# MLP phase of the local layers: the accumulation loop of the second projection on the tensor engine, and the placement of the layer-norm steps within a chunk on the vector engine

A Trainium2 kernel in raw Bass, reviewed for correctness before it was run.

## The reference

~~~python
import numpy as np
import jax
import jax.numpy as jnp
def _softmax(x, axis=-1):
    return jax.nn.softmax(x, axis=axis)
def _gelu(x):
    return jax.nn.gelu(x, approximate=True)
def _silu(x):
    return jax.nn.silu(x)
def _sigmoid(x):
    return jax.nn.sigmoid(x)
def _layernorm(x, axis=-1, eps=1e-05):
    m = jnp.mean(x, axis=axis, keepdims=True)
    v = jnp.var(x, axis=axis, keepdims=True)
    return (x - m) / jnp.sqrt(v + eps)
def _scatter_add(tgt, idx, src, axis=0):
    return tgt.at[idx].add(src)
def _segment_sum(src, seg, n):
    return jax.ops.segment_sum(src, seg, n)
kernel_name = 'mk_prb_d1_jaxref_r4_29a738'
def setup_inputs(seed: int=0):
    np.random.seed(seed)
    _w = jnp.asarray
    def _L0_attn_setup():
        import jax, jax.numpy as jnp
        import numpy as np
        import math
        B, T, E, H = (4, 512, 256, 16)
        D = E // H
        rng = jax.random.key(seed)
        k1, k2, k3, k4, k5 = jax.random.split(rng, 5)
        scale_w = 1.0 / math.sqrt(E)
        return {'query': jax.random.normal(k1, (B, T, E), jnp.float32), 'key': jax.random.normal(k2, (B, T, E), jnp.float32), 'value': jax.random.normal(k3, (B, T, E), jnp.float32), 'in_proj_weight': jax.random.normal(k4, (3 * E, E), jnp.float32) * scale_w, 'out_proj_weight': jax.random.normal(k5, (E, E), jnp.float32) * scale_w}
    _L0_attn_in = _L0_attn_setup()
    def _L0_ffn_setup():
        import jax, jax.numpy as jnp
        import numpy as np
        DIM = 256
        DEPTH = 2
        HEADS = 8
        DIM_HEAD = 64
        WINDOW = 128
        INNER = HEADS * DIM_HEAD
        HID = int(DIM * 4 * 2 / 3)
        B, N = (2, 2048)
        QK_SCALE = 8.0
        def shift_token(t):
            t1, t2 = jnp.split(t, 2, axis=-1)
            t2 = jnp.pad(t2, ((0, 0), (1, 0), (0, 0)))[:, :-1]
            return jnp.concatenate([t1, t2], axis=-1)
        def l2norm(t):
            return t / jnp.clip(jnp.linalg.norm(t, axis=-1, keepdims=True), 1e-12)
        def rotate_half(x):
            x1, x2 = jnp.split(x, 2, axis=-1)
            return jnp.concatenate([-x2, x1], axis=-1)
        def rotary_xpos(q, k):
            n = q.shape[-2]
            half_idx = jnp.arange(0, DIM_HEAD, 2, dtype=jnp.float32)
            inv_freq = 1.0 / 10000.0 ** (half_idx / DIM_HEAD)
            t = jnp.arange(n, dtype=jnp.float32)
            freqs = t[:, None] * inv_freq[None, :]
            freqs = jnp.concatenate([freqs, freqs], axis=-1)
            base = (half_idx + 0.4 * DIM_HEAD) / (1.4 * DIM_HEAD)
            power = (t - n // 2) / float(WINDOW // 2)
            scale = base[None, :] ** power[:, None]
            scale = jnp.concatenate([scale, scale], axis=-1)
            cos, sin = (jnp.cos(freqs), jnp.sin(freqs))
            q = q * cos * scale + rotate_half(q) * sin * scale
            k = k * cos / scale + rotate_half(k) * sin / scale
            return (q, k)
        def local_attention(q, k, v):
            b, h, n, d = q.shape
            w = n // WINDOW
            bq = q.reshape(b, h, w, WINDOW, d) * QK_SCALE
            bk = k.reshape(b, h, w, WINDOW, d)
            bv = v.reshape(b, h, w, WINDOW, d)
            def look_around(t):
                p = jnp.pad(t, ((0, 0), (0, 0), (1, 0), (0, 0), (0, 0)))
                return jnp.concatenate([p[:, :, :w], p[:, :, 1:]], axis=3)
            bk, bv = (look_around(bk), look_around(bv))
            bt = jnp.arange(n).reshape(w, WINDOW)
            btp = jnp.pad(bt, ((1, 0), (0, 0)), constant_values=-1)
            btk = jnp.concatenate([btp[:w], btp[1:]], axis=1)
            sim = jnp.einsum('bhwid,bhwjd->bhwij', bq, bk)
            i = bt[:, :, None]
            j = btk[:, None, :]
            mask = (i < j) | (i > j + WINDOW) | (j == -1)
            sim = jnp.where(mask, -jnp.finfo(sim.dtype).max, sim)
            attn = jax.nn.softmax(sim, axis=-1)
            out = jnp.einsum('bhwij,bhwjd->bhwid', attn, bv)
            return out.reshape(b, h, n, d)
        def _layer(x, wqkv, qs, ksc, wo, lg, lb, w1, b1, w2, b2):
            b, n, _ = x.shape
            h = shift_token(x)
            qkv = h @ wqkv
            q, k, v = jnp.split(qkv, 3, axis=-1)
            to_heads = lambda t: t.reshape(b, n, HEADS, DIM_HEAD).transpose(0, 2, 1, 3)
            q, k, v = (to_heads(q), to_heads(k), to_heads(v))
            q = l2norm(q) * qs
            k = l2norm(k) * ksc
            q, k = rotary_xpos(q, k)
            o = local_attention(q, k, v)
            o = o.transpose(0, 2, 1, 3).reshape(b, n, INNER)
            x = x + o @ wo
            h = shift_token(x)
            mu = h.mean(-1, keepdims=True)
            var = h.var(-1, keepdims=True)
            h = (h - mu) / jnp.sqrt(var + 1e-05) * lg + lb
            h = h @ w1 + b1
            a, g = jnp.split(h, 2, axis=-1)
            h = a * jax.nn.gelu(g, approximate=False)
            x = x + h @ w2 + b2
            return x
        key = jax.random.key(seed)
        ks = jax.random.split(key, 6)
        return {'x': jax.random.normal(ks[0], (B, N, DIM), jnp.float32), 'wqkv': jax.random.normal(ks[1], (DEPTH, DIM, 3 * INNER), jnp.float32) * 0.02, 'q_scale': jnp.ones((DEPTH, DIM_HEAD), jnp.float32), 'k_scale': jnp.ones((DEPTH, DIM_HEAD), jnp.float32), 'wo': jax.random.normal(ks[2], (DEPTH, INNER, DIM), jnp.float32) * 0.02, 'ln_g': jnp.ones((DEPTH, DIM), jnp.float32), 'ln_b': jnp.zeros((DEPTH, DIM), jnp.float32), 'w1': jax.random.normal(ks[3], (DEPTH, DIM, 2 * HID), jnp.float32) * 0.02, 'b1': jnp.zeros((DEPTH, 2 * HID), jnp.float32), 'w2': jax.random.normal(ks[4], (DEPTH, HID, DIM), jnp.float32) * 0.02, 'b2': jnp.zeros((DEPTH, DIM), jnp.float32)}
    _L0_ffn_in = _L0_ffn_setup()
    _d = {'L0_attn_query': _L0_attn_in['query'], 'L0_attn_key': _L0_attn_in['key'], 'L0_attn_value': _L0_attn_in['value'], 'L0_attn_in_proj_weight': _L0_attn_in['in_proj_weight'], 'L0_attn_out_proj_weight': _L0_attn_in['out_proj_weight'], 'L0_ffn_wqkv': _L0_ffn_in['wqkv'], 'L0_ffn_q_scale': _L0_ffn_in['q_scale'], 'L0_ffn_k_scale': _L0_ffn_in['k_scale'], 'L0_ffn_wo': _L0_ffn_in['wo'], 'L0_ffn_ln_g': _L0_ffn_in['ln_g'], 'L0_ffn_ln_b': _L0_ffn_in['ln_b'], 'L0_ffn_w1': _L0_ffn_in['w1'], 'L0_ffn_b1': _L0_ffn_in['b1'], 'L0_ffn_w2': _L0_ffn_in['w2'], 'L0_ffn_b2': _L0_ffn_in['b2']}
    _x0 = _d['L0_attn_query']
    _d['L0_attn_query'] = jax.random.normal(jax.random.fold_in(jax.random.key(seed), 1), (4, 1024, 256), dtype=_x0.dtype)
    del _x0
    return _d
def reference(L0_attn_query, L0_attn_key, L0_attn_value, L0_attn_in_proj_weight, L0_attn_out_proj_weight, L0_ffn_wqkv, L0_ffn_q_scale, L0_ffn_k_scale, L0_ffn_wo, L0_ffn_ln_g, L0_ffn_ln_b, L0_ffn_w1, L0_ffn_b1, L0_ffn_w2, L0_ffn_b2):
    def _L0_attn_ref(query, key, value, in_proj_weight, out_proj_weight):
        import jax, jax.numpy as jnp
        import numpy as np
        import math
        B, T, E, H = (4, 512, 256, 16)
        D = E // H
        b, t, e = query.shape
        qkv = jnp.einsum('bte,fe->btf', query, in_proj_weight).reshape(b, t, 3, H, D)
        q = jnp.transpose(qkv[:, :, 0], (0, 2, 1, 3))
        k = jnp.transpose(qkv[:, :, 1], (0, 2, 1, 3))
        v = jnp.transpose(qkv[:, :, 2], (0, 2, 1, 3))
        q = q / math.sqrt(D)
        scores = jnp.einsum('bhqd,bhkd->bhqk', q, k)
        pos = jnp.arange(t)
        causal = pos[:, None] >= pos[None, :]
        scores = jnp.where(causal[None, None], scores, jnp.float32(-jnp.inf))
        attn = jax.nn.softmax(scores, axis=-1)
        out = jnp.einsum('bhqk,bhkd->bhqd', attn, v)
        out = jnp.transpose(out, (0, 2, 1, 3)).reshape(b, t, e)
        out = jnp.einsum('bte,fe->btf', out, out_proj_weight)
        return out
    def _L0_ffn_ref(x, wqkv, q_scale, k_scale, wo, ln_g, ln_b, w1, b1, w2, b2):
        import jax, jax.numpy as jnp
        import numpy as np
        DIM = 256
        DEPTH = 2
        HEADS = 8
        DIM_HEAD = 64
        WINDOW = 128
        INNER = HEADS * DIM_HEAD
        HID = int(DIM * 4 * 2 / 3)
        B, N = (2, 2048)
        QK_SCALE = 8.0
        def shift_token(t):
            t1, t2 = jnp.split(t, 2, axis=-1)
            t2 = jnp.pad(t2, ((0, 0), (1, 0), (0, 0)))[:, :-1]
            return jnp.concatenate([t1, t2], axis=-1)
        def l2norm(t):
            return t / jnp.clip(jnp.linalg.norm(t, axis=-1, keepdims=True), 1e-12)
        def rotate_half(x):
            x1, x2 = jnp.split(x, 2, axis=-1)
            return jnp.concatenate([-x2, x1], axis=-1)
        def rotary_xpos(q, k):
            n = q.shape[-2]
            half_idx = jnp.arange(0, DIM_HEAD, 2, dtype=jnp.float32)
            inv_freq = 1.0 / 10000.0 ** (half_idx / DIM_HEAD)
            t = jnp.arange(n, dtype=jnp.float32)
            freqs = t[:, None] * inv_freq[None, :]
            freqs = jnp.concatenate([freqs, freqs], axis=-1)
            base = (half_idx + 0.4 * DIM_HEAD) / (1.4 * DIM_HEAD)
            power = (t - n // 2) / float(WINDOW // 2)
            scale = base[None, :] ** power[:, None]
            scale = jnp.concatenate([scale, scale], axis=-1)
            cos, sin = (jnp.cos(freqs), jnp.sin(freqs))
            q = q * cos * scale + rotate_half(q) * sin * scale
            k = k * cos / scale + rotate_half(k) * sin / scale
            return (q, k)
        def local_attention(q, k, v):
            b, h, n, d = q.shape
            w = n // WINDOW
            bq = q.reshape(b, h, w, WINDOW, d) * QK_SCALE
            bk = k.reshape(b, h, w, WINDOW, d)
            bv = v.reshape(b, h, w, WINDOW, d)
            def look_around(t):
                p = jnp.pad(t, ((0, 0), (0, 0), (1, 0), (0, 0), (0, 0)))
                return jnp.concatenate([p[:, :, :w], p[:, :, 1:]], axis=3)
            bk, bv = (look_around(bk), look_around(bv))
            bt = jnp.arange(n).reshape(w, WINDOW)
            btp = jnp.pad(bt, ((1, 0), (0, 0)), constant_values=-1)
            btk = jnp.concatenate([btp[:w], btp[1:]], axis=1)
            sim = jnp.einsum('bhwid,bhwjd->bhwij', bq, bk)
            i = bt[:, :, None]
            j = btk[:, None, :]
            mask = (i < j) | (i > j + WINDOW) | (j == -1)
            sim = jnp.where(mask, -jnp.finfo(sim.dtype).max, sim)
            attn = jax.nn.softmax(sim, axis=-1)
            out = jnp.einsum('bhwij,bhwjd->bhwid', attn, bv)
            return out.reshape(b, h, n, d)
        def _layer(x, wqkv, qs, ksc, wo, lg, lb, w1, b1, w2, b2):
            b, n, _ = x.shape
            h = shift_token(x)
            qkv = h @ wqkv
            q, k, v = jnp.split(qkv, 3, axis=-1)
            to_heads = lambda t: t.reshape(b, n, HEADS, DIM_HEAD).transpose(0, 2, 1, 3)
            q, k, v = (to_heads(q), to_heads(k), to_heads(v))
            q = l2norm(q) * qs
            k = l2norm(k) * ksc
            q, k = rotary_xpos(q, k)
            o = local_attention(q, k, v)
            o = o.transpose(0, 2, 1, 3).reshape(b, n, INNER)
            x = x + o @ wo
            h = shift_token(x)
            mu = h.mean(-1, keepdims=True)
            var = h.var(-1, keepdims=True)
            h = (h - mu) / jnp.sqrt(var + 1e-05) * lg + lb
            h = h @ w1 + b1
            a, g = jnp.split(h, 2, axis=-1)
            h = a * jax.nn.gelu(g, approximate=False)
            x = x + h @ w2 + b2
            return x
        for l in range(DEPTH):
            x = _layer(x, wqkv[l], q_scale[l], k_scale[l], wo[l], ln_g[l], ln_b[l], w1[l], b1[l], w2[l], b2[l])
        return x
    x = L0_attn_query
    xn = _layernorm(x, axis=-1)
    x = x + _L0_attn_ref(xn, L0_attn_key, L0_attn_value, L0_attn_in_proj_weight, L0_attn_out_proj_weight) + _L0_ffn_ref(xn, L0_ffn_wqkv, L0_ffn_q_scale, L0_ffn_k_scale, L0_ffn_wo, L0_ffn_ln_g, L0_ffn_ln_b, L0_ffn_w1, L0_ffn_b1, L0_ffn_w2, L0_ffn_b2)
    return x
_drawn_inputs = setup_inputs
def setup_inputs(seed=0):
    import zlib
    import numpy as np
    out = dict(_drawn_inputs(seed))
    spreads = {'L0_ffn_q_scale': (1.0, 0.6),
     'L0_ffn_k_scale': (1.0, 0.6),
     'L0_ffn_ln_g': (1.0, 0.6),
     'L0_ffn_ln_b': (0.0, 0.8),
     'L0_ffn_b1': (0.0, 0.8),
     'L0_ffn_b2': (0.0, 0.1)}
    factors = {'L0_ffn_wqkv': 3.395, 'L0_ffn_wo': 3.323}
    for name, (base, spread) in spreads.items():
        noise = np.random.default_rng([zlib.crc32(name.encode()), seed]).standard_normal(out[name].shape)
        drawn = base * np.exp(spread * noise) if base else spread * noise
        out[name] = jnp.asarray(drawn.astype(out[name].dtype))
    for name, factor in factors.items():
        out[name] = (out[name] * factor).astype(out[name].dtype)
    return out
~~~

## The kernel before

This version passed the check below.

Parts that the change does not touch are left out, as marked.

~~~python
from contextlib import ExitStack
import concourse.bass as bass
from concourse import mybir
F32 = mybir.dt.float32
F32R = mybir.dt.float32r
BF16 = mybir.dt.bfloat16
ALU = mybir.AluOpType
ACT = mybir.ActivationFunctionType
AX = mybir.AxisListType
P = 128
B, T, E = 4, 1024, 256
TILES = B * T // P
CHUNK = 512
CT = CHUNK // P
CHUNKS = B * T // CHUNK
KE = E // P
EPS = 1e-5
NEG = -3e38
HC, DC = 16, 16
UNITS = B * HC
KT = T // P
STACK = 4 * DC
KROWS = 96
VW = 32
DEPTH, HL, DL = 2, 8, 64
INNER = HL * DL
HID = 682
HT = 6
HIDP = HT * P
HI, LO = 0, 1
PRODUCTS = ((HI, HI), (HI, LO), (LO, HI))
# ... lines 32 to 39 left out
def build(nc, x, w_in, w_out, w_qkv, w_o, w1, w2, ln_gb, b1, b2, qk_scale, trig, out):
    layer_in = nc.dram_tensor("layer_in", (DEPTH + 1, B, 1 + T, E), F32, kind="Internal").ap()
    layer_mid = nc.dram_tensor("layer_mid", (DEPTH, B, 1 + T, E), F32, kind="Internal").ap()
    q_parts = nc.dram_tensor("q_parts", (UNITS, 2 * DC, T), F32, kind="Internal").ap()
    k_parts = nc.dram_tensor("k_parts", (UNITS, 2 * DC, T), F32, kind="Internal").ap()
    neg_max = nc.dram_tensor("neg_max", (4, 2, T), F32, kind="Internal").ap()
    attn_out = nc.dram_tensor("attn_out", (TILES, P, E), F32, kind="Internal").ap()
    with ExitStack() as top:
        def tensor(ctx, name, shape, dt=F32):
            return ctx.enter_context(nc.sbuf_tensor(name, shape, dt))
        def psum(ctx, name, shape):
            return ctx.enter_context(nc.psum_tensor(name, shape, F32))
        def sem(name):
            return top.enter_context(nc.semaphore(name))
# ... lines 54 to 77 left out
def project(nc, ctx, tensor, psum, sem, x, w_in, w_out, layer_in, layer_mid, q_parts, k_parts,
# ... lines 79 to 112 left out
    DVE_LN = 2 * CT
    with nc.Block() as block:
# ... lines 115 to 131 left out
        def _(sp):
# ... lines 133 to 145 left out
            def store_qk(i, j):
                for m in range(4):
                    dst, h0 = (q_parts, k_parts)[m // 2], i * HC + m % 2 * (HC // 2)
                    for part in (HI, LO):
                        sp.wait_ge((qk_hi, qk_lo)[part], 4 * (2 * i + j) + m + 1)
                        sp.dma_start(dst[bass.ds(h0, HC // 2), part * DC:(part + 1) * DC, j * CHUNK:(j + 1) * CHUNK],
                                     qk[j][:, part, m, :].bitcast(F32)).then_inc(qk_stored[j], 16)
            for j in range(2):
                load_x(0, j)
# ... lines 155 to 256 left out
        def _(pe):
# ... lines 258 to 268 left out
            def project_qk(i, j):
# ... lines 270 to 273 left out
                for m in range(4):
                    products(pe, ps_qk[:, m, :], lambda part, f: win_s[:, part, f, m * P:(m + 1) * P],
                             lambda part, f: xt[j][:, part, f, :], KE).then_inc(qk_made, 1)
            def project_v(i, j):
                c = 2 * i + j
# ... lines 279 to 297 left out
            step(B - 1, 1, last=True)
def products(pe, out, stationary, moving, tiles):
    steps = [(f, a, b) for f in range(tiles) for a, b in PRODUCTS]
    for n, (f, a, b) in enumerate(steps):
        mm = pe.matmul(out, stationary(a, f), moving(b, f), start=n == 0, stop=n == len(steps) - 1)
    return mm
PIECES = [(t, k0, min(CHUNK, (t + 1) * P - k0)) for t in range(KT) for k0 in range(0, (t + 1) * P, CHUNK)]
PIECES_AT = (3, 2, 3, 2, 1, 1, 0, 0)
AHEAD = 2
RING = 4
MAXIMUM_SLOTS = len(PIECES) + 1
SLOTS = MAXIMUM_SLOTS + 2
# ... lines 310 to 335 left out
def attend(nc, ctx, tensor, psum, sem, w_qkv, w_o, w_raw, weights_in, q_parts, k_parts, neg_max, attn_out,
# ... lines 337 to 373 left out
    LOADS = 6 * 16
    CONSTANTS = 5 * RING + 3
    with nc.Block() as block:
# ... lines 377 to 416 left out
        def _(sp):
            sp.wait_ge(rows_made, CONSTANTS)
            def load(i, j):
# ... lines 420 to 423 left out
                for r, part in ((2, LO), (3, HI)):
                    sp.dma_start(ks[j][r * DC:(r + 1) * DC, :].bitcast(F32),
                                 k_parts[u, part * DC:(part + 1) * DC, :]).then_inc(loaded[j], 16)
                sp.dma_start(qs[j][64:66, :].bitcast(F32), zeros[0:2, :]).then_inc(loaded[j], 16)
            def maximum_rows(i, j):
# ... lines 429 to 563 left out
        def _(act):
# ... lines 565 to 577 left out
            def step(i):
                for j in range(RING):
                    u = RING * i + j
                    for kt in range(KT):
                        exp_tile(u, kt)
                        if kt == 2 and not (isinstance(u, int) and u == 0):
                            keep_sums(u - 1, (j - 1) % 2)
            act.wait_ge(rows_made, CONSTANTS)
# ... lines 586 to 590 left out
        def _(dve):
            constants = [(t[j][64:KROWS, :].bitcast(F32), 0.0) for j in range(RING) for t in (qs, ks)]
            constants += [(vs[j][:, :, DC:VW], 0.0) for j in range(RING)]
            constants += [(prob_a[:, r, 0:r * P], 0.0) for r in range(1, 4)]
            zeroed = len(constants)
            constants += [(ks[j][64:66, :].bitcast(F32), 1.0) for j in range(RING)]
            constants += [(vs[j][:, :, DC:DC + 1], 1.0) for j in range(RING)]
            for n, (rows, value) in enumerate(constants):
                if n == zeroed:
                    dve.wait_ge(rows_made, zeroed)
                dve.memset(rows, value).then_inc(rows_made, 1)
            assert len(constants) == CONSTANTS
            def piece(half, k, n, bank):
                t, k0, keys = PIECES[k]
                col = t if k0 == 0 else KT + t - 4
                dve.wait_ge(slot_made, n + 1)
                dve.tensor_reduce(maxima[half][:, col:col + 1], ps_s[:, bank, 0:keys], AX.X, ALU.max).then_inc(slot_used, 1)
                if k == len(PIECES) - 1:
                    dve.wait_ge(slot_used, n + 1)
                    dve.tensor_tensor(maxima[half][:, 4:KT], maxima[half][:, 4:KT], maxima[half][:, KT:KT + 4], ALU.max).then_inc(max_ready, 1)
            def finish_maxima(i, j, n, bank):
                u = RING * i + j
                dve.wait_ge(slot_made, n + 1)
                if not (isinstance(i, int) and i == 0 and j < 2):
                    dve.wait_ge(parts_ready, u - 1)
                dve.tensor_scalar(minus_max[j % 2][:], ps_s[0:KT, bank, 0:P], -1.0, None, ALU.mult).then_inc(slot_used, 1)
                dve.wait_ge(slot_used, n + 1)
                dve.sem_inc(minus_ready, 1)
            def output(i, j, c, n, bank):
                dve.wait_ge(slot_made, n + 1)
                if c == 0 and not (isinstance(i, int) and i == 0 and j == 0):
                    dve.wait_ge(out_done, RING * i + j)
                dve.tensor_reduce(folded[:, c, :, 0:DC + 1],
# ... lines 624 to 628 left out
            def step(i):
                for j in range(RING):
                    n, bank = first_slot(i, j)
                    for e, (_, kind, which) in enumerate(uses(i, j)):
                        where = n + e, (bank + e) % 2
                        if kind == "piece":
# ... lines 635 to 639 left out
            for u in range(AHEAD):
                n = MAXIMUM_SLOTS * u
                for k in range(len(PIECES)):
                    piece(u, k, n + k, (n + k) % 2)
                n += len(PIECES)
                finish_maxima(0, u, n, n % 2)
            step(0)
# ... lines 647 to 652 left out
WINDOWS = TILES
PER_BATCH = WINDOWS // B
PAIRS = HL // 2
TURNS = 5
def local_layers(nc, ctx, tensor, psum, sem, w_raw, weights_in, layer_in, layer_mid, w_qkv, w_o, w1, w2, ln_gb, b1, b2,
                 qk_scale, trig, ident, ident_bf):
    class Arena:
        def __init__(self, name, dt, words):
            self.whole, self.words, self.at = tensor(ctx, name, [P, words], dt), words, 0
        def take(self, *shape):
            n = 1
            for s in shape:
                n *= s
            part = self.whole[:, self.at:self.at + n]
            self.at += n
            assert self.at <= self.words
            if len(shape) == 1:
                return part
            names = "abcd"[:len(shape)]
            return part.rearrange(f"p ({' '.join(names)}) -> p {' '.join(names)}", **dict(zip(names, shape)))
    plain, rounded = Arena("plain", F32, 10240), Arena("rounded", F32R, 9728)
    wqkv_s = tensor(ctx, "wqkv_s", [P, 2, KE, 3 * INNER], F32R)
    wo_s = tensor(ctx, "wo_s", [P, 2, PAIRS, E], F32R)
    w1_s = tensor(ctx, "w1_s", [P, 2, KE, 2 * HIDP], F32R)
    w2_s = tensor(ctx, "w2_s", [P, 2, HT, E], F32R)
    gb = tensor(ctx, "gb", [P, 2, KE])
    b1_t = tensor(ctx, "b1_t", [P, 2 * HT])
    b2_t = tensor(ctx, "b2_t", [P, E])
    scale_t = tensor(ctx, "scale_t", [P, 4, DL])
# ... lines 682 to 715 left out
    ft = rounded.take(2, KE, CHUNK)
    hid = rounded.take(2, HT, CHUNK)
    ps_h = psum(ctx, "l_ps_h", [P, CHUNK])
    ps_qk = psum(ctx, "l_ps_qk", [P, 2, CHUNK])
# ... lines 720 to 723 left out
    ps_ft = ps_qk
    ps_out = ps_s
    ps_ga = [(ps_h, ps_v), (ps_ta, ps_td)]
    def sems(names):
# ... lines 728 to 737 left out
    f_stats, f_aggr, f_var, f_rstd, f_norm, f_turned, f_affine, f_hi, f_lo = sems(
        "f_stats f_aggr f_var f_rstd f_norm f_turned f_affine f_hi f_lo")
    g_made, a_made, gate_ready, hid_ready, hid_hi, hid_lo, f_made, f_res, f_ready = sems(
        "g_made a_made gate_ready hid_ready hid_hi hid_lo f_made f_res f_ready")
    h_in, res_in, mid_out, f_in, fres_in, f_out = ([sem(f"l_{n}{j}") for j in range(2)]
                                                   for n in ("h_in", "res_in", "mid_out", "f_in", "fres_in", "f_out"))
    WI, CI = WINDOWS // 2, CHUNKS // 2
    QKV_IN, MLP_IN = 4 * 16, 4 * 16
    def is_first(i, j=0):
        return isinstance(i, int) and i == 0 and j == 0
    def side(tile, s):
        return tile[:, s * HL:(s + 1) * HL]
    def is_window(i, j, *which):
        return isinstance(i, int) and 2 * i + j in which
    def away(i, j, n):
        return i + (j + n) // 2, (j + n) % 2
    with nc.Block() as block:
        @block.gpsimd
        def _(pool):
# ... lines 757 to 795 left out
            def inverse_deviation(l, i, j):
                t = CHUNKS * l + 2 * i + j
                pool.wait_ge(f_var, t + 1)
                pool.tensor_tensor(rstd, var_eps, minus_half[:, 0:CT], ALU.pow).then_inc(f_rstd, 1)
            def input_lo(l, i, j):
                t = CHUNKS * l + 2 * i + j
                for f in range(KE):
                    pool.wait_ge(f_hi, KE * t + f + 1)
                    pool.tensor_tensor(ft[:, LO, f, :], affine[:, f, :], ft[:, HI, f, :], ALU.subtract).then_inc(f_lo, 1)
            def chunk(l, i, j, last=False):
                t = CHUNKS * l + 2 * i + j
                if not last:
                    inverse_deviation(l, i + j, 1 - j)
                pool.wait_ge(fres_in[j], 16 * (CI * l + i + 1))
                pool.tensor_tensor(fres[j], fres[j], b2_t[:].unsqueeze(1).broadcast_to([P, CT, E]), ALU.add).then_inc(f_res, 1)
                for k in range(HT):
                    pool.wait_ge(hid_hi, HT * t + k + 1)
                    pool.tensor_tensor(hid[:, LO, k, :], hidden[k % 2], hid[:, HI, k, :], ALU.subtract).then_inc(hid_lo, 1)
                if not last:
                    input_lo(l, i + j, 1 - j)
# ... lines 816 to 829 left out
        def _(sp):
# ... lines 831 to 857 left out
            def chunk(l, i, j, last):
                t = CHUNKS * l + 2 * i + j
                if not last:
                    sp.wait_ge(f_turned, KE * (t + 1))
# ... lines 862 to 866 left out
            def layer(l, last=False):
# ... lines 868 to 873 left out
                sp.dma_start(w_raw[:, 0:KE * 2 * HIDP].rearrange("p (k n) -> p k n", k=KE),
                             w1[l].rearrange("(k p) n -> p k n", p=P)).then_inc(weights_in, 16)
                sp.dma_start(w_raw[:, KE * 2 * HIDP:KE * 2 * HIDP + HT * E].rearrange("p (k n) -> p k n", k=HT),
                             w2[l].rearrange("(k p) n -> p k n", p=P)).then_inc(weights_in, 16)
                sp.dma_start(b1_t[:], b1[l]).then_inc(weights_in, 16)
# ... lines 879 to 909 left out
        def _(pe):
# ... lines 911 to 920 left out
            def project_side(l, i, j, s):
# ... lines 922 to 924 left out
                if not is_first(i, j):
                    pe.wait_ge(crossed_ready, 2 * t - s)
                    pe.wait_ge(sq_ready, 2 * t - s)
                products(pe, ps_qk[:, s, :], lambda part, f: ht[j][:, part, f, :],
                         lambda part, f: wqkv_s[:, part, f, s * INNER:(s + 1) * INNER], KE).then_inc(qk_made, 1)
            def turned_tile(t, n, even, first=False):
                if not (first and n == 0):
                    pe.wait_ge(ta_used if even else td_used, TURNS * t + n)
                return ps_ta if even else ps_td, ta_made if even else td_made
            def stacks(l, i, j, n):
                t = WINDOWS * l + 2 * i + j
                if n != 1:
                    pe.wait_ge(u_lo, 2 * t + 1 + n // 2)
                halves, part = ((halves_k, HI), (halves_k, LO), (halves_q, HI))[n]
                for even in (True, False):
                    out, made = turned_tile(t, n, even, is_first(i, j))
                    for q in range(4):
                        rows = halves[:, q + (0 if even else 4), part:part + 2, :].rearrange("p s d -> p (s d)")
                        mm = pe.transpose(out[:, q * P:(q + 1) * P], rows.bitcast(F32), ident[:])
                    mm.then_inc(made, 1)
            def project_v(l, i, j):
# ... lines 946 to 948 left out
                elif not is_first(i, j):
                    pe.wait_ge(y_ready, t - 1)
                products(pe, ps_v[:], lambda part, f: ht[j][:, part, f, :],
                         lambda part, f: wqkv_s[:, part, f, 2 * INNER:3 * INNER], KE).then_inc(v_made, 1)
            def scores(l, i, j, p):
                t = WINDOWS * l + 2 * i + j
# ... lines 955 to 961 left out
                for h2 in range(2):
                    for part in (HI, LO):
                        mm = pe.matmul(ps_s[:, p % 2, h2 * 2 * P:(h2 + 1) * 2 * P], queries[:, 2 * p + h2, :],
                                       keys[:, part, 2 * p + h2].rearrange("p s n -> p (s n)"), start=False, stop=h2 == 1 and part == LO)
                mm.then_inc(s_made, 1)
            def turn_prob(l, i, j, p):
# ... lines 968 to 989 left out
            def project_out(l, i, j):
# ... lines 991 to 994 left out
                else:
                    pe.wait_ge(v_kept, t + 2)
                products(pe, ps_v[:, 0:E], lambda part, f: heads[:, part, f, :], lambda part, f: wo_s[:, part, f, :],
                         PAIRS).then_inc(y_made, 1)
            def step(l, i, j, before=True, next1=True, next2=True):
                stacks(l, i, j, 0)
                if before:
                    weighted(l, *away(i, j, -1), PAIRS - 1)
                stacks(l, i, j, 1)
                stacks(l, i, j, 2)
                if next2:
                    turn_h(l, *away(i, j, 2))
                if before:
                    project_out(l, *away(i, j, -1))
                scores(l, i, j, 0)
                scores(l, i, j, 1)
                if next1:
                    project_v(l, *away(i, j, 1))
                scores(l, i, j, 2)
                turn_prob(l, i, j, 0)
                scores(l, i, j, 3)
                turn_prob(l, i, j, 1)
                weighted(l, i, j, 0)
                if next2:
                    project_side(l, *away(i, j, 2), 1)
                turn_prob(l, i, j, 2)
                weighted(l, i, j, 1)
                if next2:
                    project_side(l, *away(i, j, 2), 0)
                turn_prob(l, i, j, 3)
                weighted(l, i, j, 2)
            def turn_f(l, i, j):
                t = CHUNKS * l + 2 * i + j
                pe.wait_ge(f_norm, t + 1)
                if not is_first(i, j):
                    pe.wait_ge(f_affine, KE * t)
                for f in range(KE):
                    for q in range(CT):
                        mm = pe.transpose(ps_ft[:, f, q * P:(q + 1) * P], fin[j][:, q, f * P:(f + 1) * P], ident[:])
                    mm.then_inc(f_turned, 1)
            def hidden_tiles(l, i, j):
                t = CHUNKS * l + 2 * i + j
                pe.wait_ge(f_lo, KE * (t + 1))
                for k in range(HT):
                    if not is_first(i, j) or k >= 2:
                        pe.wait_ge(hid_ready, HT * t + k - 1)
                    for which, made in ((1, g_made), (0, a_made)):
                        c0 = which * HIDP + k * P
                        products(pe, ps_ga[k % 2][1 - which][:], lambda part, f: w1_s[:, part, f, c0:c0 + P],
                                 lambda part, f: ft[:, part, f, :], KE).then_inc(made, 1)
            def project_hidden(l, i, j):
                t = CHUNKS * l + 2 * i + j
                pe.wait_ge(hid_lo, HT * (t + 1))
                for q in range(CT):
                    if q % 2 == 0 and not is_first(i, j):
                        pe.wait_ge(f_ready, 2 * t - 1 + q // 2)
                    mm = products(pe, ps_out[:, q // 2, (q % 2) * E:(q % 2 + 1) * E],
                                  lambda part, f: hid[:, part, f, q * P:(q + 1) * P], lambda part, f: w2_s[:, part, f, :], HT)
                    if q % 2:
                        mm.then_inc(f_made, 1)
            def chunk(l, i, j, last=False):
                hidden_tiles(l, i, j)
                if not last:
                    turn_f(l, i + j, 1 - j)
                project_hidden(l, i, j)
            pe.wait_ge(masks_made, 5)
            with pe.Fori(0, DEPTH) as l:
                pe.wait_ge(weights_split, 4 * l + 2)
                turn_h(l, 0, 0)
                for s in (1, 0):
                    project_side(l, 0, 0, s)
                turn_h(l, 0, 1)
                project_v(l, 0, 0)
                for s in (1, 0):
                    project_side(l, 0, 1, s)
                step(l, 0, 0, before=False)
                step(l, 0, 1)
                with pe.Fori(1, WI - 1) as i:
                    for j in range(2):
                        step(l, i, j)
                step(l, WI - 1, 0, next2=False)
                step(l, WI - 1, 1, next1=False, next2=False)
                weighted(l, WI - 1, 1, PAIRS - 1)
                project_out(l, WI - 1, 1)
                pe.wait_ge(weights_split, 4 * l + 4)
                turn_f(l, 0, 0)
                for j in range(2):
                    chunk(l, 0, j)
                with pe.Fori(1, CI - 1) as i:
                    for j in range(2):
                        chunk(l, i, j)
                chunk(l, CI - 1, 0)
                chunk(l, CI - 1, 1, last=True)
        @block.scalar
        def _(act):
            def project(l, i, j):
                t = WINDOWS * l + 2 * i + j
                act.wait_ge(h_turned, t + 1)
                if not (isinstance(i, int) and i == 0):
                    act.wait_ge(v_made, t - 1)
                act.activation(ht[j][:, HI].rearrange("p f n -> p (f n)"), ps_h[:, 0:E], ACT.Copy).then_inc(h_hi, 1)
            def squares(l, i, j, s):
                n = 2 * (WINDOWS * l + 2 * i + j) + 1 - s
# ... lines 1098 to 1112 left out
            def stack(l, i, j, n):
                t = WINDOWS * l + 2 * i + j
                act.wait_ge(ta_made, TURNS * t + n + 1)
                if n == 0 and not is_first(i, j):
                    act.wait_ge(s_made, PAIRS * t)
                out = queries[:, 0:4, :] if n == 2 else keys[:, n, 0:4, j, :]
# ... lines 1119 to 1137 left out
            def turned_prob(l, i, j, p):
                t = WINDOWS * l + 2 * i + j
                act.wait_ge(ta_made, TURNS * t + 4 + p // 2)
                if p == 0 and not is_first(i, j):
                    act.wait_ge(o_made, t)
                if p == 2:
# ... lines 1144 to 1174 left out
            def affine_tiles(l, i, j):
                t = CHUNKS * l + 2 * i + j
                for f in range(KE):
                    act.wait_ge(f_turned, KE * t + f + 1)
# ... lines 1179 to 1182 left out
            def hidden_hi(t, k, first):
                act.wait_ge(hid_ready, HT * t + k + 1)
                if k == 0 and not first:
                    act.wait_ge(f_made, 2 * t)
                act.activation(hid[:, HI, k, :], hidden[k % 2], ACT.Copy).then_inc(hid_hi, 1)
            def chunk(l, i, j, last=False):
                t = CHUNKS * l + 2 * i + j
                for k in range(HT):
                    act.wait_ge(g_made, HT * t + k + 1)
                    if not is_first(i, j) or k >= 2:
                        act.wait_ge(hid_ready, HT * t + k - 1)
                    act.activation(gate[k % 2], ps_ga[k % 2][0][:], ACT.Gelu, bias=b1_t[:, HT + k:HT + k + 1]).then_inc(gate_ready, 1)
                    if k:
                        hidden_hi(t, k - 1, is_first(i, j))
                hidden_hi(t, HT - 1, is_first(i, j))
                if not last:
                    affine_tiles(l, i + j, 1 - j)
# ... lines 1200 to 1205 left out
            with act.Fori(0, DEPTH) as l:
# ... lines 1207 to 1222 left out
                act.wait_ge(weights_in, (QKV_IN + MLP_IN) * (l + 1))
                weights_hi_parts(((w1_s, KE, 2 * HIDP), (w2_s, HT, E)))
                step(l, WI - 1, 1, next1=False, next2=False)
                outputs_hi(l, WI - 1, 1)
# ... lines 1227 to 1235 left out
        def _(dve):
            def split_weights(l, base, parts):
                at = 0
                for n, (dst, k, cols) in enumerate(parts):
                    raw = w_raw[:, at:at + k * cols].rearrange("p (k n) -> p k n", k=k)
                    at += k * cols
# ... lines 1242 to 1271 left out
            def stack(l, i, j, n):
                t = WINDOWS * l + 2 * i + j
                dve.wait_ge(td_made, TURNS * t + n + 1)
                if n == 0 and not is_first(i, j):
                    dve.wait_ge(s_made, PAIRS * t)
                out = queries[:, 4:8, :] if n == 2 else keys[:, n, 4:8, j, :]
# ... lines 1278 to 1290 left out
            def turned_prob(t, p, skip):
                dve.wait_ge(td_made, TURNS * t + 4 + p // 2)
                if p == 1 and not skip:
                    dve.wait_ge(o_made, t)
                if p == 3:
                    dve.wait_ge(o_part, 2 * t + 2)
                dve.tensor_copy(prob_t[1].rearrange("p h s n -> p (h s n)"), ps_td[:]).then_inc(td_used, 1)
            def outputs_lo(l, i, j):
                t = WINDOWS * l + 2 * i + j
                dve.wait_ge(o_hi, t + 1)
                dve.tensor_tensor(heads[:, LO].rearrange("p f n -> p (f n)"), ps_h[:],
                                  heads[:, HI].rearrange("p f n -> p (f n)"), ALU.subtract).then_inc(o_lo, 1)
            def add_residual(l, i, j):
                t = WINDOWS * l + 2 * i + j
                dve.wait_ge(y_made, t + 1)
                dve.wait_ge(res_in[j], 16 * (WI * l + i + 1))
                if not is_window(i, j, 0, 1):
                    dve.wait_ge(mid_out[j], 16 * (WI * l + i))
                dve.tensor_tensor(mid[j], ps_v[:, 0:E], res[j], ALU.add).then_inc(y_ready, 1)
            def step(l, i, j, before=True, next1=True, next2=True):
                t = WINDOWS * l + 2 * i + j
                stack(l, i, j, 0)
                if next1:
                    norms(l, *away(i, j, 1), 0)
                stack(l, i, j, 1)
                if before:
                    outputs_lo(l, *away(i, j, -1))
                stack(l, i, j, 2)
                if next2:
                    project(l, *away(i, j, 2))
                if before:
                    add_residual(l, *away(i, j, -1))
                maxima(t, 0)
                maxima(t, 1)
                normalise(t, 0)
                normalise(t, 1)
                maxima(t, 2)
                turned_prob(t, 1, is_first(i, j))
                maxima(t, 3)
                normalise(t, 2)
                if next1:
                    rotate(l, *away(i, j, 1), 0)
                normalise(t, 3)
                if next2:
                    rotate(l, *away(i, j, 2), 1)
                    norms(l, *away(i, j, 2), 1)
                turned_prob(t, 3, is_first(i, j))
            def layer_norm(l, i, j):
                t = CHUNKS * l + 2 * i + j
                dve.wait_ge(f_in[j], 32 * (CI * l + i + 1))
                for q in range(CT):
                    dve.bn_stats(stats[:, q, :], fin[j][:, q, :]).then_inc(f_stats, 1)
                dve.wait_ge(f_stats, CT * (t + 1))
                dve.sem_inc(f_counted, 1)
                for q in range(CT):
                    dve.bn_aggr(mean_var[:, q, :], stats[:, q, :]).then_inc(f_aggr, 1)
                dve.wait_ge(f_aggr, CT * (t + 1))
                dve.tensor_scalar(var_eps, mean_var[:, :, 1], EPS, None, ALU.add).then_inc(f_var, 1)
                dve.wait_ge(f_rstd, t + 1)
                for q in range(CT):
                    ins = dve.tensor_scalar(fin[j][:, q, :], fin[j][:, q, :], mean_var[:, q, 0:1], rstd[:, q:q + 1],
                                            ALU.subtract, ALU.mult)
                ins.then_inc(f_norm, 1)
            def split_input(l, i, j):
                t = CHUNKS * l + 2 * i + j
                for f in range(KE):
                    dve.wait_ge(f_affine, KE * t + f + 1)
                    dve.tensor_copy(ft[:, HI, f, :], affine[:, f, :]).then_inc(f_hi, 1)
            def chunk(l, i, j, last=False):
                t = CHUNKS * l + 2 * i + j
                if not last:
                    layer_norm(l, i + j, 1 - j)
                for k in range(HT):
                    dve.wait_ge(a_made, HT * t + k + 1)
                    dve.wait_ge(gate_ready, HT * t + k + 1)
                    if not is_first(i, j) or k >= 2:
                        dve.wait_ge(hid_lo, HT * t + k - 1)
                    dve.scalar_tensor_tensor(out=hidden[k % 2], in0=ps_ga[k % 2][1][:], scalar=b1_t[:, k:k + 1],
                                             in1=gate[k % 2], op0=ALU.add, op1=ALU.mult).then_inc(hid_ready, 1)
                if not last:
                    split_input(l, i + j, 1 - j)
                dve.wait_ge(f_res, t + 1)
                if not (isinstance(i, int) and i == 0):
                    dve.wait_ge(f_out[j], 16 * (CI * l + i))
                for half in range(2):
                    dve.wait_ge(f_made, 2 * t + half + 1)
                    dve.tensor_tensor(fout[j][:, 2 * half:2 * half + 2, :], ps_out[:, half, :].rearrange("p (q e) -> p q e", q=2),
                                      fres[j][:, 2 * half:2 * half + 2, :], ALU.add).then_inc(f_ready, 1)
            dve.wait_ge(const_made, 5)
            both = lambda tile: tile[:].unsqueeze(1).broadcast_to([P, 2, P])
            dve.memset(mask_even[:, 0, :, 1, :], NEG).then_inc(masks_made, 1)
            for g in range(4):
                dve.tensor_copy(mask_even[:, g, :, 0, :], both(own_mask))
                if g:
                    dve.tensor_copy(mask_even[:, g, :, 1, :], both(before_mask))
            dve.tensor_copy(mask_odd[:, :, 0, :], both(before_mask)).then_inc(masks_made, 1)
            dve.tensor_copy(mask_odd[:, :, 1, :], both(own_mask)).then_inc(masks_made, 1)
            dve.memset(keys[:, :, :, 1, :].bitcast(F32), 0.0).then_inc(masks_made, 1)
            dve.memset(values[:, 1], 0.0).then_inc(masks_made, 1)
            dve.wait_ge(trig_in, 16)
            with dve.Fori(0, DEPTH) as l:
                dve.wait_ge(weights_in, (QKV_IN + MLP_IN) * l + QKV_IN)
                split_weights(l, 0, ((wqkv_s, KE, 3 * INNER), (wo_s, PAIRS, E)))
                dve.tensor_tensor(rotary[:].rearrange("p w s c d -> p w (s c) d"), trig_t[:],
                                  scale_t[:].unsqueeze(1).broadcast_to([P, PER_BATCH, 4, DL]), ALU.mult).then_inc(trig_scaled, 1)
                dve.wait_ge(trig_scaled, l + 1)
                project(l, 0, 0)
                for s in (1, 0):
                    rotate(l, 0, 0, s)
                    norms(l, 0, 0, s)
                project(l, 0, 1)
                rotate(l, 0, 1, 1)
                norms(l, 0, 1, 1)
                step(l, 0, 0, before=False)
                for m in range(1, 4):
                    step(l, m // 2, m % 2)
                with dve.Fori(2, WI - 1) as i:
                    for j in range(2):
                        step(l, i, j)
                step(l, WI - 1, 0, next2=False)
                step(l, WI - 1, 1, next1=False, next2=False)
                outputs_lo(l, WI - 1, 1)
                add_residual(l, WI - 1, 1)
                dve.wait_ge(weights_in, (QKV_IN + MLP_IN) * (l + 1))
                split_weights(l, 2, ((w1_s, KE, 2 * HIDP), (w2_s, HT, E)))
                layer_norm(l, 0, 0)
                split_input(l, 0, 0)
                for j in range(2):
                    chunk(l, 0, j)
                with dve.Fori(1, CI - 1) as i:
                    for j in range(2):
                        chunk(l, i, j)
                chunk(l, CI - 1, 0)
                chunk(l, CI - 1, 1, last=True)
def finish(nc, ctx, tensor, psum, sem, x, layer_in, attn_out, ident, wout_s, out):
    ain = [tensor(ctx, f"ain{j}", [P, CT, E]) for j in range(2)]
    xres = [tensor(ctx, f"xres{j}", [P, CT, E]) for j in range(2)]
    lres = [tensor(ctx, f"lres{j}", [P, CT, E]) for j in range(2)]
    yout = [tensor(ctx, f"yout{j}", [P, CT, E]) for j in range(2)]
    at = [tensor(ctx, f"at{j}", [P, 2, KE, CHUNK], F32R) for j in range(2)]
    ps_at = psum(ctx, "ps_at", [P, KE, CHUNK])
    ps_y = psum(ctx, "ps_y", [P, 2, 2, E])
    a_in, r_in, stored = ([sem(f"o_{n}{j}") for j in range(2)] for n in ("a_in", "r_in", "stored"))
    turned, hi, lo, added, made, ready = (sem("o_" + n) for n in ("turned", "hi", "lo", "added", "made", "ready"))
    with nc.Block() as block:
        @block.sync
        def _(sp):
            def load(i, j):
                rows = slice(j * CHUNK, (j + 1) * CHUNK)
                sp.dma_start(ain[j][:], attn_out[bass.ds(2 * CT * i + CT * j, CT)].rearrange("q p e -> p q e")).then_inc(a_in[j], 16)
                sp.dma_start(xres[j][:], x[i, rows, :].rearrange("(q p) e -> p q e", p=P)).then_inc(r_in[j], 16)
                sp.dma_start(lres[j][:], layer_in[DEPTH, i, 1 + j * CHUNK:1 + (j + 1) * CHUNK, :]
                             .rearrange("(q p) e -> p q e", p=P)).then_inc(r_in[j], 16)
            def store(i, j):
                sp.wait_ge(ready, 2 * (2 * i + j + 1))
                sp.dma_start(out[i, j * CHUNK:(j + 1) * CHUNK, :].rearrange("(q p) e -> p q e", p=P), yout[j][:]).then_inc(stored[j], 16)
            for j in range(2):
                load(0, j)
            with sp.Fori(0, B - 1) as i:
                for j in range(2):
                    store(i, j)
                    load(i + 1, j)
            for j in range(2):
                store(B - 1, j)
            for j in range(2):
                sp.wait_ge(stored[j], 16 * B)
        @block.gpsimd
        def _(pool):
            with pool.Fori(0, B) as i:
                for j in range(2):
                    pool.wait_ge(r_in[j], 32 * (i + 1))
                    pool.tensor_tensor(xres[j][:], xres[j][:], lres[j][:], ALU.add).then_inc(added, 1)
        @block.tensor
        def _(pe):
            def chunk(i, j):
# ... lines 1466 to 1476 left out
                for q in range(CT):
                    mm = products(pe, ps_y[:, q // 2, q % 2, :], lambda part, f: at[j][:, part, f, q * P:(q + 1) * P],
                                  lambda part, f: wout_s[:, part, f, :], KE)
                    if q % 2:
                        mm.then_inc(made, 1)
# ... lines 1482 to 1534 left out
def kernel(L0_attn_query, L0_attn_key, L0_attn_value, L0_attn_in_proj_weight, L0_attn_out_proj_weight,
# ... lines 1536 to 1551 left out
    arrays = {
# ... lines 1553 to 1559 left out
        "ln_gb": np.stack([on_partitions(np.asarray(L0_ffn_ln_g), KE), on_partitions(np.asarray(L0_ffn_ln_b), KE)], axis=2),
        "b1": np.concatenate([on_partitions(padded(b1[:, :HID], 1), HT), on_partitions(padded(b1[:, HID:], 1), HT)], axis=2),
        "b2": repeated(np.asarray(L0_ffn_b2)),
        "qk_scale": repeated(np.stack([qs, qs[:, swap], ks, ks[:, swap]], axis=1)),
# ... lines 1564 to 1567 left out
    for name, a in arrays.items():
        arrays[name] = np.ascontiguousarray(a)
        aps[name] = nc.dram_tensor("in_" + name, a.shape, mybir.dt.from_np(a.dtype), kind="ExternalInput").ap()
    aps["out"] = nc.dram_tensor("out_0", (B, T, E), F32, kind="ExternalOutput").ap()
# ... lines 1572 to 1575 left out
~~~

## The change

The change aims to shorten the stalls between chunks in the feed-forward half of each local layer. On the tensor engine, `project_hidden` starts accumulating when five of the six hidden tiles are split into high and low parts, and waits for the sixth only before its first use. On the vector engine the next chunk's layer norm is cut into `deviation` (statistics and variance) and `layer_norm` (normalisation). These run after hidden tiles 0 and 2 of the current chunk, so the first hidden tile is no longer held behind the whole norm and the Pool engine's `pow` overlaps with gating work.

~~~diff
--- before.py
+++ after.py
@@ -1043,14 +1043,19 @@
                         products(pe, ps_ga[k % 2][1 - which][:], lambda part, f: w1_s[:, part, f, c0:c0 + P],
                                  lambda part, f: ft[:, part, f, :], KE).then_inc(made, 1)
             def project_hidden(l, i, j):
                 t = CHUNKS * l + 2 * i + j
-                pe.wait_ge(hid_lo, HT * (t + 1))
+                pe.wait_ge(hid_lo, HT * (t + 1) - 1)
                 for q in range(CT):
                     if q % 2 == 0 and not is_first(i, j):
                         pe.wait_ge(f_ready, 2 * t - 1 + q // 2)
-                    mm = products(pe, ps_out[:, q // 2, (q % 2) * E:(q % 2 + 1) * E],
-                                  lambda part, f: hid[:, part, f, q * P:(q + 1) * P], lambda part, f: w2_s[:, part, f, :], HT)
+                    for f in range(HT):
+                        if q == 0 and f == HT - 1:
+                            pe.wait_ge(hid_lo, HT * (t + 1))
+                        for n, (a, b) in enumerate(PRODUCTS):
+                            mm = pe.matmul(ps_out[:, q // 2, (q % 2) * E:(q % 2 + 1) * E], hid[:, a, f, q * P:(q + 1) * P],
+                                           w2_s[:, b, f, :], start=f == 0 and n == 0,
+                                           stop=f == HT - 1 and n == len(PRODUCTS) - 1)
                     if q % 2:
                         mm.then_inc(f_made, 1)
             def chunk(l, i, j, last=False):
                 hidden_tiles(l, i, j)
@@ -1334,9 +1339,9 @@
                 if next2:
                     rotate(l, *away(i, j, 2), 1)
                     norms(l, *away(i, j, 2), 1)
                 turned_prob(t, 3, is_first(i, j))
-            def layer_norm(l, i, j):
+            def deviation(l, i, j):
                 t = CHUNKS * l + 2 * i + j
                 dve.wait_ge(f_in[j], 32 * (CI * l + i + 1))
                 for q in range(CT):
                     dve.bn_stats(stats[:, q, :], fin[j][:, q, :]).then_inc(f_stats, 1)
@@ -1345,8 +1350,10 @@
                 for q in range(CT):
                     dve.bn_aggr(mean_var[:, q, :], stats[:, q, :]).then_inc(f_aggr, 1)
                 dve.wait_ge(f_aggr, CT * (t + 1))
                 dve.tensor_scalar(var_eps, mean_var[:, :, 1], EPS, None, ALU.add).then_inc(f_var, 1)
+            def layer_norm(l, i, j):
+                t = CHUNKS * l + 2 * i + j
                 dve.wait_ge(f_rstd, t + 1)
                 for q in range(CT):
                     ins = dve.tensor_scalar(fin[j][:, q, :], fin[j][:, q, :], mean_var[:, q, 0:1], rstd[:, q:q + 1],
                                             ALU.subtract, ALU.mult)
@@ -1357,17 +1364,19 @@
                     dve.wait_ge(f_affine, KE * t + f + 1)
                     dve.tensor_copy(ft[:, HI, f, :], affine[:, f, :]).then_inc(f_hi, 1)
             def chunk(l, i, j, last=False):
                 t = CHUNKS * l + 2 * i + j
-                if not last:
-                    layer_norm(l, i + j, 1 - j)
                 for k in range(HT):
                     dve.wait_ge(a_made, HT * t + k + 1)
                     dve.wait_ge(gate_ready, HT * t + k + 1)
                     if not is_first(i, j) or k >= 2:
                         dve.wait_ge(hid_lo, HT * t + k - 1)
                     dve.scalar_tensor_tensor(out=hidden[k % 2], in0=ps_ga[k % 2][1][:], scalar=b1_t[:, k:k + 1],
                                              in1=gate[k % 2], op0=ALU.add, op1=ALU.mult).then_inc(hid_ready, 1)
+                    if k == 0 and not last:
+                        deviation(l, i + j, 1 - j)
+                    if k == 2 and not last:
+                        layer_norm(l, i + j, 1 - j)
                 if not last:
                     split_input(l, i + j, 1 - j)
                 dve.wait_ge(f_res, t + 1)
                 if not (isinstance(i, int) and i == 0):
@@ -1412,8 +1421,9 @@
                 outputs_lo(l, WI - 1, 1)
                 add_residual(l, WI - 1, 1)
                 dve.wait_ge(weights_in, (QKV_IN + MLP_IN) * (l + 1))
                 split_weights(l, 2, ((w1_s, KE, 2 * HIDP), (w2_s, HT, E)))
+                deviation(l, 0, 0)
                 layer_norm(l, 0, 0)
                 split_input(l, 0, 0)
                 for j in range(2):
                     chunk(l, 0, j)
~~~

## The check

The check is the build for the chip, then a run in the instruction-level simulator with its race detector on. The run must end, and the outputs must be finite and agree with the reference within bounds. The ways it can end:

A. it passes
B. a data race: two accesses to the same memory (SBUF, PSUM or DRAM) that nothing orders, a PSUM bank conflict among them
C. a semaphore race: a wait that different increments can meet, or an increment or clear that is not ordered with a wait and can change what the wait sees
D. deadlock or hang: instructions wait on each other for ever, whether the build finds the cycle, the simulator stops, or the run times out
E. NaN or inf turns up in an output or on the way
F. wrong values: finite, but they differ from the reference by more than the check allows
G. a read of memory that was never written or still holds another tile's data, or an access out of bounds
H. the build refuses the kernel: no space, an operand or instruction that the hardware rules do not allow, or a check of the builder such as low-precision accumulation
I. the chip stops the program with an error

## The review, before the run

The greatest risk is a new cycle, because `deviation` and `layer_norm` for chunk t+1 now sit behind work of chunk t.

**Pool and DVE.** Pool opens chunk t with `inverse_deviation`, which waits for `f_var` at t+2. Only after that, and after `fres_in`, does it produce any `hid_lo` of chunk t.
- DVE at k=0 needs `hid_lo` ≥ 6t-1, which chunk t-1 supplies in full (6t). It then runs `deviation` and raises `f_var`.
- DVE at k=1 needs 6t, also already there. At k=2 it needs 6t+1, Pool's first tile, and Pool is free by then.
- `layer_norm` after k=2 waits for `f_rstd`, which Pool raised before its tile loop. No cycle. With `deviation` after k=2 instead, Pool and DVE would have blocked each other; k=0 is early enough.

**PE and ACT.** `hidden_tiles` of t needs `f_lo` of t (made in chunk t-1) and `hid_ready`. `turn_f` of t+1 comes after it and needs `f_norm`, raised after k=2. ACT reaches `affine_tiles` of t+1 after all its gates, and DVE reaches `split_input` after k=5. No cycle.

**SP.** `fin` of t+1 can load once chunk t-1 is turned. The bodies of the SP loads are not shown. `f_counted` for t+1 now follows k=0 of t. That tile needs only `fin` up to t, `fres` up to t-1 and older stores, and the old order already required all of those before the same increment. Moving it adds no SP dependency.

**Counts.** The prelude calls `deviation(l, 0, 0)` then `layer_norm(l, 0, 0)`. Chunks 0 to 6 of a layer each call both for the next chunk, and the last calls neither, so each runs eight times per layer. `f_stats`, `f_aggr`, `f_var`, `f_rstd` and `f_norm` keep their totals.

**Small buffers.** The calls strictly alternate.
- `stats` is rewritten only after the earlier `f_aggr` wait.
- `var_eps` is rewritten only after DVE has passed the earlier `f_rstd`, so Pool's read is finished.
- `rstd` is rewritten by Pool after `f_var` of t+1, which follows the earlier normalisation on DVE; the `f_affine` waits also lie between.
- `mean_var` is read after `f_aggr` in `deviation`, and nothing rewrites it between k=0 and k=2.
- `fin[1 - j]` is normalised in place after `f_stats` has passed, and PE reads it after `f_norm`.

**`project_hidden`.** Pool is the only writer of `hid_lo` and works in order of k, so 6t+5 proves low tiles 0 to 4. Each low tile follows its `hid_hi`, so the high tiles written by ACT are ordered too. Tile 5 is first touched at q=0, f=5, behind `pe.wait_ge(hid_lo, HT * (t + 1))`. Later q follow that wait in PE order. ACT overwrites `hid` for the next chunk only after `f_made` reaches 2(t+1), which is unchanged.

**PSUM.** The loop keeps the order of `products`: f outer, `PRODUCTS` inner, start only at f=0, n=0, stop only at the eighteenth matmul. The two q of one bank run one after the other. The Trainium skill's "PSUM — Partial Sum Buffer" page says a first matmul clears written bits, not data, over the bank, so the finished half survives the other half's start. `f_ready` still guards reuse of `ps_out`. A wait inside a group puts no other matmul into it. `ps_ga` and `ps_ft` keep their guards.

**Loop indices.** `i + j, 1 - j` is the earlier argument form, and the offset wait values resemble existing ones such as `HT * t + k - 1`. Operand shapes and dtypes are the same.

**Numerics.** Same operations in the same accumulation order, so results should match the earlier version.

The place that deserves the least trust is `deviation` after k=0, since Pool's whole chunk hangs on it. The numbers close it.

A 92%, B 2%, C 1%, D 3%, E 0.3%, F 0.7%, G 0.3%, H 0.5%, I 0.2%.

Forecast: A.

## The result

The version passed the check.

## Which parts matter

Each of these was run through the same check:

- the change without its part at lines 1047 to 1047 (from `pe.wait_ge(hid_lo, HT * (t + 1))`) of the kernel before: passed the check
- the change without its part at lines 1051 to 1052 (from `mm = products(pe, ps_out[:, q // 2, (q % 2) * E:(q % 2 + 1) * E],`) of the kernel before: failed with a data race ("RaceCondition: Single-core race (core 0) / READ(rounded) without proper synchronization with prior op WRITE(rounded) which is Activation instruction #1298, but this READ is only synchronized with Activation instructions through #1297. / Prior Instruction I-8121 : ACT Activation wait:S[l_hid_ready]>=R[Activation_tmp_8113] out=[dt.float32r@rounded_set+4608:[[9728, 128], [1, 512]]] in=[dt.float32@plain_set+8704:[[10240, 128], [1, 512]], 0, 1, 0] func=ActivationFunctionType.Copy  update:S[l_hid_hi]++1")

## Why

The passing run covers the whole change. Two further runs, each with one part left out, decide the tensor-engine half. No run separates the vector-engine half, so for that half the code carries the argument.

**The lowered wait and the wait inside the loop.** `pe.wait_ge(hid_lo, HT * (t + 1) - 1)` lets PE start at 6t+5. Pool raises `hid_lo` once per tile, in order of `k`, and each raise follows `pool.wait_ge(hid_hi, HT * t + k + 1)`. So 6t+5 covers low tiles 0 to 4 from Pool and high tiles 0 to 4 from ACT, and says nothing about tile 5. Tile 5 is first read at `q == 0`, `f == HT - 1`, behind `pe.wait_ge(hid_lo, HT * (t + 1))`. The later `q` come after that wait in PE's program order.

The runs agree with this.
- With the old `products` call under the lowered wait, the check stopped with a race. The write is ACT's `Copy` that raises `l_hid_hi`, and the reader was "only synchronized with Activation instructions through #1297" when it needed #1298.
- In code, the `hidden_hi` calls for tiles 4 and `HT - 1` are neighbours on ACT, which fits tile 4 covered and tile 5 not. The reported offset 4608 fits as well if `ft` starts at 0 in the arena: `ft` takes 2048 words and five tiles take 2560. The arena's start at that point is not visible, so this match is an inference.
- With the early wait left at the full count, the check passed. The lowered wait is therefore not needed for correctness. A second wait before the first read of tile 5, which the split loop provides, becomes necessary once that wait is lowered.

**The accumulation group.** The hand-written loop keeps `f` outermost and `PRODUCTS` inside. It has one `start` at `f == 0 and n == 0` and one `stop` at the last product. The mid-group wait inserts no other matmul. A `start` that ignored `f` would have restarted the sum at every tile (not run).

**`deviation` after k=0.** Pool's `chunk` begins with `inverse_deviation` for the next chunk, which waits for `f_var` at t+2. Its `hid_lo` work comes after that. On DVE, tiles k=0 and k=1 wait for 6t-1 and 6t, which the chunk before supplies. Tile k=2 waits for 6t+1, Pool's first tile of this chunk. `deviation` stands before that wait, so Pool is released in time. Had it stood after k=2, DVE would wait at k=2 for Pool's tile while Pool waited earlier in its own code for the `f_var` that DVE raises later: a cycle (not run).

**`layer_norm` after k=2.** It waits for `f_rstd`, which Pool raises before its tile loop. It must stay before `split_input`, because that waits for `f_affine`. `f_affine` needs `f_turned`, which needs the `f_norm` raised by `layer_norm`. Moved behind `split_input`, DVE would wait on itself (not run).

**The single small buffers.** `deviation` and `layer_norm` alternate strictly.
- `var_eps` is rewritten only after DVE has passed the earlier `f_rstd`.
- `rstd` and `mean_var` are rewritten only after the `f_affine` waits of the chunk whose normalisation read them.
- The prelude `deviation(l, 0, 0)` keeps the count at eight per layer. Without it, `layer_norm(l, 0, 0)` would wait for an `f_rstd` that Pool cannot raise without a matching `f_var` (not run).

**Not settled.** Apart from the kernel before, which passed with both steps ahead of k=0, no run shows which other DVE placements would hold.

## On a chip

The pass does not show that the stalls between chunks became shorter; no timing is shown anywhere. The Trainium skill's page "TensorE: Matmul & The Clock Gate" says that an idle window of about 3.4 µs halves the array clock, but no run here shows whether the new mid-group wait ever lasts that long, so that remains to be measured.

## The review in hindsight

The forecast was right. The deciding step was "6t+5 proves low tiles 0 to 4", followed by "Each low tile follows its `hid_hi`, so the high tiles written by ACT are ordered too". Together with the placement of the second wait before tile 5, this is the line that the run with the old `products` call drew: the race fell on an ACT write of a high tile, one instruction beyond what the wait covered.

On DVE, counting `hid_lo` at k=0, 1 and 2 against Pool's opening `f_var` wait was the right test for a cycle. It also named a placement that, by the code, would have failed (not run).

The argument on `f_counted` was sound for what DVE needs before raising it.

## What to carry to other kernels

When a wait is lowered so that a consumer starts early, list which tiles the lower count proves, for every engine that writes them, and find the second wait before the first read of each remaining tile. Here the lowered wait with the old unsplit loop raced on the last tile, while the split loop under the full wait passed: the lowered wait must not arrive without the second wait, though the split loop can arrive alone. Where each raise of the last stage's count follows a wait on the earlier stage for that tile, as on Pool here, the count also covers the earlier stage for the same tiles; do not take it to cover later tiles.
